# A change to a kernel

A Trainium2 kernel in raw Bass. Each change is traced through the code before it is run; then its result is given, and at the end why.

## The inputs

From the reference program:

~~~python
kernel_name = 'mk_early_fusion_d1_tok_img1024_r4_fcfea9'
~~~

The reference program's inputs, by name, type and shape:

~~~text
x: float32 [32, 3, 96, 96]
txt: float32 [32, 128, 256]
L0_tok_W: float32 [768, 256]
L0_attn_Wq: float32 [256, 256]
L0_attn_bq: float32 [256]
L0_attn_Wk: float32 [256, 256]
L0_attn_bk: float32 [256]
L0_attn_Wv: float32 [256, 256]
L0_attn_bv: float32 [256]
L0_attn_Wo: float32 [256, 256]
L0_attn_bo: float32 [256]
L0_ffn_g_shared: float32 [256]
L0_ffn_W1_s: float32 [2, 256, 1024]
L0_ffn_b1_s: float32 [2, 1024]
L0_ffn_W2_s: float32 [2, 1024, 256]
L0_ffn_b2_s: float32 [2, 256]
L0_ffn_g_routed: float32 [256]
L0_ffn_W1_r: float32 [8, 256, 1024]
L0_ffn_b1_r: float32 [8, 1024]
L0_ffn_W2_r: float32 [8, 1024, 256]
L0_ffn_b2_r: float32 [8, 256]
L0_ffn_centroids: float32 [256, 8]
~~~

## The kernel

This version passes the check below. Parts that the changes do not touch are left out, as marked.

~~~python
import concourse.bass as bass
from concourse import mybir
from contextlib import ExitStack
F32 = mybir.dt.float32
F16 = mybir.dt.float16
BF16 = mybir.dt.bfloat16
I32 = mybir.dt.int32
ACT = mybir.ActivationFunctionType
ALU = mybir.AluOpType
AX = mybir.AxisListType.X
P = 128
BATCH, CHANNELS, IMAGE, PATCH = 32, 3, 96, 16
# ... lines 13 to 19 left out
HEADS, HD = 16, 16
HG = P // HD
# ... lines 22 to 26 left out
def reached(value, n):
    return not isinstance(value, int) or value >= n
# ... lines 29 to 33 left out
def patch_embed(nc, x, W, patches, txt, A, T):
    NT = BATCH * NPATCH // P
    PER = 3
    with ExitStack() as ctx:
# ... lines 38 to 53 left out
        t_done, t_copied, mm_done, h_copied, h_stored = (
            sem("t_done"), sem("t_copied"), sem("mm_done"), sem("h_copied"), sem("h_stored"))
# ... lines 56 to 59 left out
        with nc.Block() as block:
# ... lines 61 to 91 left out
            def _(dve):
# ... lines 93 to 95 left out
                with dve.Fori(0, NT // PER) as r:
                    for u in range(PER):
                        dve.wait_ge(t_done, r * PER + u + 1)
# ... lines 99 to 105 left out
            def _(act):
                for n, y in enumerate(range(1, GRID, 2)):
                    act.wait_ge(plane_in[y], 16)
                    act.activation(dst[:, y], src[:, y], ACT.Copy).then_inc(reordered_a, 1)
                with act.Fori(0, NT // PER) as r:
                    for u in range(PER):
                        act.wait_ge(mm_done, r * PER + u + 1)
                        act.activation(h_out[:, bass.ds(r * PER + u, 1), :].rearrange("p a d -> p (a d)"),
                                       ps[6 + u % 2][:, 0:D], ACT.Copy).then_inc(h_copied, 1)
            @block.tensor
            def _(pe):
                pe.wait_ge(row_in[0], 16)
                pe.wait_ge(tok_w_in, 16)
                for r in range(NT // PER):
                    for u in range(PER):
# ... lines 121 to 127 left out
                        mm.then_inc(t_done, 1)
# ... lines 129 to 134 left out
                            mm = pe.matmul(ps[6 + u % 2][:, 0:D], rowsT[:, u, k * P:(k + 1) * P], w_sb[:, k, :],
                                           start=k == 0, stop=k == FLAT // P - 1)
                        mm.then_inc(mm_done, 1)
def moments_of(dve, stats, mean, squares, gap, sem, count):
    dve.tensor_tensor(gap[:], stats[:, :, 1], stats[:, :, 4], ALU.subtract)
    dve.tensor_tensor(mean[:], stats[:, :, 1], stats[:, :, 4], ALU.add)
    dve.tensor_tensor(squares[:], stats[:, :, 2], stats[:, :, 5], ALU.add).then_inc(sem, 1)
    dve.wait_ge(sem, count + 1)
    dve.tensor_tensor(gap[:], gap[:], gap[:], ALU.mult)
    dve.tensor_scalar(mean[:], mean[:], 0.5, None, ALU.mult).then_inc(sem, 1)
    dve.wait_ge(sem, count + 2)
    dve.scalar_tensor_tensor(squares[:], gap[:], D / 4, squares[:], ALU.mult, ALU.add).then_inc(sem, 1)
    dve.wait_ge(sem, count + 3)
def row_statistics(dve, stats, rows, sem):
    def one(i):
        row = lambda t: t[:, bass.ds(i, 1), :].rearrange("p a d -> p (a d)")
        dve.bn_stats(row(stats), row(rows)).then_inc(sem, 1)
    count = rows.shape[1]
    with dve.Fori(0, count // 4) as i:
        for u in range(4):
            one(4 * i + u)
    for i in range(count // 4 * 4, count):
        one(i)
def attention(nc, A, T, w1s, w2s):
    STEPS = 2 * BATCH
    GD = HG * HD
    PAIRS = HG // 2
    HALF = P // 2
    VW = HD + 1
    HI, LO = 0, 1
    with ExitStack() as ctx:
        sb = lambda n, s, d=F32: ctx.enter_context(nc.sbuf_tensor(n, s, d))
        sem = lambda n: ctx.enter_context(nc.semaphore(n))
        NB = BATCH + 2
        h_text, stats, w_in, b_in, bo = (T[n] for n in ("h_text", "ln_stats", "attn_w_in", "attn_b", "bo"))
        assert h_text.shape[1] == NB
        h_patch = sb("h_patch", [NPATCH, NB, D])
        mean = sb("ln_mean", [P, 2 * NB])
        mean_gap = sb("ln_mean_gap", [P, 2 * NB])
        rstd = sb("ln_rstd", [P, 2 * NB])
        expo = sb("ln_expo", [P, 2 * NB])
        w = sb("attn_w", [P, 4, 2, KD, D], F16)
        big, big_all = sb("attn_big", [P, 7]), sb("attn_big_all", [P, 7])
        power, inv_power = sb("attn_power", [P, 4]), sb("attn_inv_power", [P, 4])
        w_scale, b_scale, back = sb("attn_w_scale", [P, 4]), sb("attn_b_scale", [P, 3]), sb("attn_back", [P, 2])
        head_of = sb("head_of", [P, HG], F16)
        one = sb("attn_one", [P, 2 * KD], F16)
        causal = sb("causal", [P, 4, TEXT], BF16)
        causal_p = sb("causal_p", [P, HG, NPATCH], BF16)
        identb = sb("identb", [P, P], BF16)
        xn = sb("xn", [P, D])
        xn_p = sb("xn_p", [NPATCH, D])
        x = [sb(f"xT{i}", [P, 2, KD, SEQ + 2 * HALF], F16) for i in range(2)]
        qk = [sb(f"qk{i}", [P, 2, 2, SEQ], F16) for i in range(2)]
        kbd = [sb(f"kbd{i}", [P, 2, HG, SEQ], F16) for i in range(2)]
        v_t = [sb(f"v_t{i}", [P, 2, HEADS, VW], F16) for i in range(2)]
        v_p = [sb(f"v_p{i}", [P, 2, HEADS // 2, 2, VW], F16) for i in range(2)]
        e_tt = [sb(f"e_tt{i}", [P, HG, TEXT]) for i in range(2)]
        e_p = [sb(f"e_p{i}", [P, 2, HG, HALF]) for i in range(2)]
        top = sb("top", [P, 2, HG])
        eT_tt = sb("eT_tt", [P, 2, HG, P], F16)
        eT_tp = sb("eT_tp", [P, 2, PAIRS, P], F16)
        eT_pp = sb("eT_pp", [P, 2, PAIRS, NPATCH], F16)
        inv, inv_p = sb("inv", [P, HG]), sb("inv_p", [NPATCH, HG])
        o, o_p = sb("attn_o", [P, D]), sb("attn_o_p", [NPATCH, D])
        oT = sb("attn_oT", [P, 2, KD, SEQ], F16)
        hb = [sb(f"hb{i}", [P, D]) for i in range(2)]
        hb_p = [sb(f"hb_p{i}", [NPATCH, D]) for i in range(2)]
        h2 = [sb(f"h2_{i}", [P, D]) for i in range(2)]
        h2_p = [sb(f"h2_p{i}", [NPATCH, D]) for i in range(2)]
        sc = ctx.enter_context(nc.psum_tensor("at_scores", [P, HG, TEXT], F32))
        sc_p = ctx.enter_context(nc.psum_tensor("at_scores_p", [P, 2, 512], F32))
        turn = [ctx.enter_context(nc.psum_tensor(f"at_turn{i}", [P, 512], F32)) for i in range(2)]
        x_ps, v_ps = (ctx.enter_context(nc.psum_tensor(n, [P, 512], F32)) for n in ("at_x", "at_v"))
        text_out = v_ps[:, 0:2 * HG * VW].rearrange("p (h a c) -> p h a c", h=HG, a=2)
        o_sum = sb("attn_o_sum", [P, HG, HD])
        top_t = sc_p[:, 0, HG * NPATCH:HG * NPATCH + HG]
        w_ps = [sc_p[:, 0], sc_p[:, 1], turn[0][:], turn[1][:]]
        ZROWS = T["xg"].shape[0] // (BATCH // 2)
        assert ZROWS * (BATCH // 2) == T["xg"].shape[0] and ZROWS * D % P == 0
# ... lines 215 to 221 stand in the diff
        with nc.Block() as block:
            @block.sync
            def _(sp):
                sp.dma_start(h_patch[:, 0:BATCH], T["patch_h"].rearrange("(b p) d -> p b d", p=NPATCH)).then_inc(S["rows_in"], 16)
            @block.gpsimd
            def _(g):
                g.memset(h_patch[:, BATCH:], 0.0).then_inc(S["gap_zeroed"], 1)
                g.memset(expo[:], -0.5).then_inc(S["gap_zeroed"], 1)
                g.wait_ge(S["bigs"], 1)
                g.partition_all_reduce(big_all[:], big[:], P, bass.bass_isa.ReduceOp.max).then_inc(S["reduced"], 1)
                def root(n):
                    own = slice(n * NB, (n + 1) * NB)
                    g.wait_ge(S["eps_done"], n + 1)
                    g.tensor_tensor(rstd[:, own], rstd[:, own], expo[:, own], ALU.pow)
                g.wait_ge(S["gap_zeroed"], 2)
                root(0)
                g.memset(zeros[:], 0.0)
                g.memset(causal[:], 0.0)
                g.memset(causal_p[:], 0.0)
                g.memset(head_of[:], 1.0)
                g.memset(one[:], 1.0)
                g.memset(identb[:], 0.0)
                for i in range(2):
                    g.memset(x[i][:], 0.0)
                    g.memset(e_p[i][:], 0.0)
                    g.memset(v_t[i][:, LO], 0.0)
                    g.memset(v_t[i][:, HI], 1.0)
                    last = g.memset(v_p[i][:], 0.0)
                last.then_inc(S["consts_done"], 1)
                g.wait_ge(S["consts_done"], 1)
                g.affine_select(out=causal[:], in_=causal[:], compare_op=ALU.is_ge, fill=MASK,
                                base=0, pattern=[[0, 4], [-1, TEXT]], channel_multiplier=1)
                g.affine_select(out=causal_p[:], in_=causal_p[:], compare_op=ALU.is_ge, fill=MASK,
                                base=0, pattern=[[0, HG], [-1, NPATCH]], channel_multiplier=1)
                g.affine_select(out=identb[:], in_=identb[:], compare_op=ALU.not_equal, fill=1.0,
                                base=0, pattern=[[-1, P]], channel_multiplier=1)
                g.affine_select(out=head_of[:], in_=head_of[:], compare_op=ALU.is_ge, fill=0.0,
                                base=0, pattern=[[-HD, HG]], channel_multiplier=1).then_inc(S["consts_done"], 1)
                g.wait_ge(S["consts_done"], 2)
                g.affine_select(out=head_of[:], in_=head_of[:], compare_op=ALU.is_ge, fill=0.0,
                                base=HD - 1, pattern=[[HD, HG]], channel_multiplier=-1).then_inc(S["consts_done"], 1)
                root(1)
            @block.vector
            def _(dve):
                n_link = [0]
                def link(ins):
                    ins.then_inc(S["chain"], 1)
                    n_link[0] += 1
                    dve.wait_ge(S["chain"], n_link[0])
                def moments(n, count):
                    own = slice(n * NB, (n + 1) * NB)
                    moments_of(dve, stats[:, n], mean[:, own], rstd[:, own], mean_gap[:, own], S["bn_done"], count)
                    dve.tensor_scalar(rstd[:, own], rstd[:, own], 1.0 / D, LN_EPS, ALU.mult, ALU.add).then_inc(S["eps_done"], 1)
                dve.tensor_reduce(big[:, 0:4], w_in[:].rearrange("p n k d -> p n (k d)"), AX, ALU.max, apply_absolute_value=True)
                dve.tensor_reduce(big[:, 4:7], b_in[:], AX, ALU.max, apply_absolute_value=True).then_inc(S["bigs"], 1)
                moments(0, 0)
                dve.wait_ge(S["reduced"], 1)
                link(dve.scalar_tensor_tensor(big_all[:, 0:3], big_all[:, 0:3], float(D), big_all[:, 4:7], ALU.mult, ALU.add))
                dve.tensor_scalar(big_all[:, 0:2], big_all[:, 0:2], 1e-5, None, ALU.max)
                link(dve.tensor_scalar(big_all[:, 2:4], big_all[:, 2:4], 1e-15, None, ALU.max))
                link(dve.tensor_scalar(power[:].bitcast(I32), big_all[:, 0:4].bitcast(I32), 0x7F800000, None, ALU.bitwise_and))
                link(dve.reciprocal(inv_power[:], power[:]))
                dve.tensor_scalar(w_scale[:, 0:3], inv_power[:, 0:3], QKV_SCALE / XA_SCALE, None, ALU.mult)
                dve.tensor_scalar(w_scale[:, 3:4], inv_power[:, 3:4], WO_SCALE, None, ALU.mult)
                dve.tensor_scalar(b_scale[:], inv_power[:, 0:3], QKV_SCALE, None, ALU.mult)
                dve.scalar_tensor_tensor(back[:, 0:1], power[:, 0:1], HD ** -0.5 / QKV_SCALE ** 2, power[:, 1:2], ALU.mult, ALU.mult)
                link(dve.scalar_tensor_tensor(back[:, 1:2], power[:, 2:3], 1 / (QKV_SCALE * WO_SCALE), power[:, 3:4], ALU.mult, ALU.mult))
                link(dve.tensor_tensor(b_in[:], b_in[:], b_scale[:].unsqueeze(2).to_broadcast([P, 3, KD]), ALU.mult))
                dve.wait_ge(S["rows_in"], 16)
                dve.wait_ge(S["gap_zeroed"], 1)
                row_statistics(dve, stats[0:NPATCH, 1], h_patch, S["bn_done"])
                dve.wait_ge(S["bn_done"], 3 + NB)
                moments(1, 3 + NB)
                dve.wait_ge(S["consts_done"], 1)
                for i in range(2):
                    for n in range(2):
                        dve.memset(v_p[i][n * HALF:(n + 1) * HALF, HI, :, n, HD:VW], 1.0)
                for n in range(4):
                    dve.wait_ge(S["w_high"], n + 1)
                    flat = lambda part: w[:, n, part].rearrange("p k d -> p (k d)")
                    dve.scalar_tensor_tensor(flat(LO), w_ps[n], w_scale[:, n:n + 1], flat(HI), ALU.mult, ALU.subtract).then_inc(S["w_low"], 1)
            @block.scalar
            def _(act):
                act.wait_ge(S["chain"], 6)
                for n in range(4):
                    act.wait_ge(S["w_turned"], n + 1)
                    act.activation(w[:, n, HI].rearrange("p k d -> p (k d)"), w_ps[n], ACT.Copy, scale=w_scale[:, n:n + 1]).then_inc(S["w_high"], 1)
# ... lines 309 to 317 left out
        PASSES = ((HI, HI), (HI, LO), (LO, HI))
# ... lines 319 to 338 left out
        def values_of(part, par):
            both = [(v_t[par][:, part, :, 0:HD], v_ps[:, 0:D].rearrange("p (h c) -> p h c", h=HEADS))]
            for n in range(2):
                rows = slice(n * HALF, (n + 1) * HALF)
                src = v_ps[rows, D:2 * D].rearrange("p (j h c) -> p j h c", h=2, c=HD)
                both.append((v_p[par][rows, part, :, n, 0:HD], src[:, :, n, :]))
            return both
        with nc.Block() as block:
            @block.tensor
            def _(pe):
# ... lines 349 to 372 left out
                def turn_text(q, projected):
                    for n in range(2):
# ... lines 375 to 378 left out
                        mm.then_inc(S["t_done"], 1)
                def turn_patches(q):
# ... lines 381 to 383 left out
                    mm.then_inc(S["t_done"], 1)
# ... lines 385 to 388 left out
                    mm.then_inc(S["t_done"], 1)
                def attend_text(par, g):
                    for h in range(HG):
                        pe.matmul(text_out[:, h, :, :], eT_tt[:, HI, h, :], v_t[par][:, :, g * HG + h, :], start=h == 0, stop=False)
                        pe.matmul(text_out[:, h, HI, :], eT_tt[:, LO, h, :], v_t[par][:, HI, g * HG + h, :], start=False, stop=False)
                def attend_patches(par, g):
# ... lines 395 to 398 left out
                    for j in range(PAIRS):
                        pair = slice(2 * j, 2 * j + 2)
                        values = v_p[par][:, :, g * PAIRS + j].rearrange("p a h c -> p h a c")
                        pe.matmul(text_out[:, pair, :, :], eT_tp[:, HI, j, :], values, start=False, stop=False)
                        mm = pe.matmul(text_out[:, pair, HI, :], eT_tp[:, LO, j, :], values[:, :, HI, :], start=False, stop=j == PAIRS - 1)
                    mm.then_inc(S["o_done"], 1)
                def turn_o():
# ... lines 406 to 409 left out
                    mm.then_inc(S["ot_done"], 1)
                def out_project():
# ... lines 412 to 414 left out
                    mm.then_inc(S["wo_done"], 1)
                def patch_scores(s, q):
                    pe.wait_ge(S["kbd_ready"], s + 1)
                    if reached(s, 1):
                        pe.wait_ge(S["shifted"], s)
# ... lines 420 to 422 left out
                    product(out[1], lambda a: qk[q][:, 0, a, 0:P], lambda c: kbd[q][:, c, :, PAT], False).then_inc(S["s_done"], 1)
                def text_scores(q):
                    for heads in QUADS:
                        pe.matmul(sc[:, heads, :], identb[:], causal[:], start=True, stop=False)
                        product(sc[:, heads, :], lambda a: qk[q][:, 0, a, TXT], lambda c: kbd[q][:, c, heads, TXT], False).then_inc(S["s_done"], 1)
                def step(s, b, u, i, live=True):
                    g, a, q = u % 2, s - 2, u % 2
                    lagged = reached(s, 2) and not (isinstance(s, int) and s >= STEPS + 2)
                    if lagged:
                        pe.wait_ge(S["exp_done"], a + 1)
                        turn_text(q, b - 1 if g == 1 and reached(b, 2) else None)
                    if reached(s, 3):
                        pe.wait_ge(S["o_ready"], s - 2)
                    if g == 0 and reached(b, 2):
                        turn_o()
                    if g == 1 and live:
                        pe.wait_ge(S["x_doubled"], b + 1)
                        values((u // 2) % 2)
                    if live:
                        pe.wait_ge(S["x_lo"], b + 1 + g)
                        pe.wait_ge(S["qk_lo"], s + 1)
                        queries_keys((u + 1) // 2 % 2, (u + 1) % 2)
                        patch_scores(s, q)
                    if lagged:
                        pe.wait_ge(S["t_lo"], ROUNDS * a + 2)
                        turn_patches(q)
                    if live:
                        text_scores(q)
                    if lagged:
                        pe.wait_ge(S["t_lo"], ROUNDS * a + 4)
                    if g == 0 and reached(b, 2):
                        pe.wait_ge(S["ot_lo"], b - 1)
                        out_project()
                    if lagged:
                        if g == 0:
                            pe.wait_ge(S["v_lo"], b)
                        elif live:
                            pe.wait_ge(S["v_lo"], b + 1)
                        attend_text((u // 2 + 1) % 2, g)
                        attend_patches((u // 2 + 1) % 2, g)
                    if g == 0 and live:
                        pe.wait_ge(S["qk_lo"], s + 2)
                        turn_xn(b + 1)
                turn_xn(0)
                pe.wait_ge(S["x_lo"], 1)
                queries_keys(0, 0)
                run(pe, step, lambda s, b, u: step(s, b, u, 0, False))
            @block.scalar
            def _(act):
                def turned_high(a, n):
                    act.wait_ge(S["t_done"], ROUNDS * a + n + 1)
                    to, src = turned(HI, n)
                    act.activation(to, src, ACT.Copy, scale=E_SCALE).then_inc(S["t_hi"], 1)
                def exponential(t):
                    return act.activation(t, t, ACT.Exp, scale=back[0:t.shape[0], 0:1])
                def x_high(b, par):
                    act.wait_ge(S["xt_done"], b + 1)
                    act.activation(x[par][:, HI, :, 0:SEQ], x_ps[:, 0:KD * SEQ].rearrange("p (k c) -> p k c", k=KD),
                                   ACT.Copy, scale=XA_SCALE).then_inc(S["x_hi"], 1)
                def qk_high(s, q):
                    act.wait_ge(S["qk_done"], s + 1)
                    for n in range(2):
                        last = act.activation(qk[q][:, n, HI, :], x_ps[:, n * SEQ:(n + 1) * SEQ], ACT.Identity, bias=b_in[:, n, q:q + 1])
                    last.then_inc(S["qk_hi"], 1)
                def step(s, b, u, i, live=True):
                    g, a = u % 2, s - 2
                    lagged = reached(s, 2) and not (isinstance(s, int) and s >= STEPS + 2)
                    if lagged:
                        turned_high(a, 0)
                        turned_high(a, 1)
                    if g == 0 and reached(b, 2):
                        act.wait_ge(S["ot_done"], b - 1)
                        for k in range(KD):
                            last = act.activation(oT[:, HI, k], v_ps[:, k * SEQ:(k + 1) * SEQ], ACT.Identity, bias=b_in[:, 2, k:k + 1])
                        last.then_inc(S["ot_hi"], 1)
                    if g == 1 and live:
                        act.wait_ge(S["v_done"], b + 1)
                        for to, src in values_of(HI, u // 2 % 2):
                            last = act.activation(to, src, ACT.Copy)
                        last.then_inc(S["v_hi"], 1)
                    if live:
                        qk_high(s + 1, (u + 1) % 2)
                    exp = reached(s, 1) and (live or u == 0)
                    if exp:
                        act.wait_ge(S["shifted"], s)
                        exponential(exponents((u + 1) % 2)[0])
                    if lagged:
                        turned_high(a, 2)
                        turned_high(a, 3)
                    if exp:
# ... lines 513 to 518 stand in the diff
                qk_high(0, 0)
                run(act, step, lambda s, b, u: step(s, b, u, 0, False))
            @block.gpsimd
            def _(g):
                def blocks(s, q):
                    g.wait_ge(S["qk_lo"], s + 1)
                    for part in (HI, LO):
                        last = g.tensor_tensor(kbd[q][:, part], qk[q][:, 1, part].unsqueeze(1).to_broadcast([P, HG, SEQ]),
                                               head_of[:].unsqueeze(2).to_broadcast([P, HG, SEQ]), ALU.mult)
                    last.then_inc(S["kbd_ready"], 1)
                def normed(b):
                    row = lambda t: t[:, bass.ds(b, 1), :].rearrange("p a d -> p (a d)")
                    sets = ((xn, h_text, b, P), (xn_p, h_patch, NB + b, NPATCH))
                    for out, src, col, n in sets:
                        last = g.tensor_tensor(out[:], row(src), mean[0:n, bass.ds(col, 1)].to_broadcast([n, D]), ALU.subtract)
                    last.then_inc(S["centred"], 1)
                    g.wait_ge(S["centred"], b + 1)
                    for out, _, col, n in sets:
                        last = g.tensor_tensor(out[:], out[:], rstd[0:n, bass.ds(col, 1)].to_broadcast([n, D]), ALU.mult)
                    last.then_inc(S["xn_ready"], 1)
                def doubled(b, par):
                    g.wait_ge(S["x_lo"], b + 1)
                    t = x[par][:].rearrange("p a k c -> p (a k) c")
                    per = [P, 2 * KD, 2, NPATCH]
                    g.tensor_tensor(t[:, :, SEQ:].rearrange("p a (n c) -> p a n c", n=2)[:, :, :, 0:NPATCH],
                                    t[:, :, PAT].unsqueeze(2).to_broadcast(per),
                                    one[:].unsqueeze(2).unsqueeze(3).to_broadcast(per), ALU.mult).then_inc(S["x_doubled"], 1)
                def step(s, b, u, i):
                    blocks(s + 1, (u + 1) % 2)
                    if u % 2 == 0:
                        doubled(b + 1, (u // 2 + 1) % 2)
                    else:
                        g.wait_ge(S["xt_done"], b + 2)
                        normed(b + 2)
                        if reached(b, 2):
                            g.wait_ge(S["h2_ready"], b - 1)
                        row = lambda t: t[:, bass.ds(b, 1), :].rearrange("p a d -> p (a d)")
                        g.tensor_tensor(hb[u // 2][:], row(h_text), bo[:], ALU.add)
                        g.tensor_tensor(hb_p[u // 2][:], row(h_patch), bo[0:NPATCH], ALU.add).then_inc(S["hb_ready"], 1)
                normed(0)
                doubled(0, 0)
                g.wait_ge(S["xt_done"], 1)
                normed(1)
                blocks(0, 0)
                run(g, step, lambda s, b, u: None)
            @block.vector
            def _(dve):
                def low(to, src, high, factor=None, bias=None):
                    if bias is not None:
                        return dve.scalar_tensor_tensor(to, src, bias, high, ALU.add, ALU.subtract)
                    return dve.scalar_tensor_tensor(to, src, factor, high, ALU.mult, ALU.subtract)
                def turned_low(a, n):
                    dve.wait_ge(S["t_hi"], ROUNDS * a + n + 1)
                    (to, src), (high, _) = turned(LO, n), turned(HI, n)
                    low(to, src, high, E_SCALE).then_inc(S["t_lo"], 1)
                def x_low(b, par):
                    dve.wait_ge(S["x_hi"], b + 1)
                    low(x[par][:, LO, :, 0:SEQ], x_ps[:, 0:KD * SEQ].rearrange("p (k c) -> p k c", k=KD),
                        x[par][:, HI, :, 0:SEQ], XA_SCALE).then_inc(S["x_lo"], 1)
                def qk_low(s, q):
                    dve.wait_ge(S["qk_hi"], s + 1)
                    for n in range(2):
                        last = low(qk[q][:, n, LO, :], x_ps[:, n * SEQ:(n + 1) * SEQ], qk[q][:, n, HI, :], bias=b_in[:, n, q:q + 1])
                    last.then_inc(S["qk_lo"], 1)
                by_patches = sc_p[:, :, 0:HG * NPATCH].rearrange("p r (h k) -> p r h k", h=HG)
                def largest_patches(s):
                    dve.wait_ge(S["s_done"], 3 * s + 1)
                    dve.tensor_reduce(top[:], by_patches, AX, ALU.max)
                def largest_text(s):
                    for n, heads in enumerate(QUADS):
                        dve.wait_ge(S["s_done"], 3 * s + 2 + n)
                        last = dve.tensor_reduce(top_t[:, heads], sc[:, heads, :], AX, ALU.max)
                    last.then_inc(S["maxed"], 1)
                    dve.wait_ge(S["maxed"], 2 * s + 1)
                    dve.tensor_tensor(top[:, 0], top[:, 0], top_t, ALU.max).then_inc(S["maxed"], 1)
                def shift(s, q):
                    dve.wait_ge(S["maxed"], 2 * s + 2)
                    dve.tensor_tensor(e_tt[q][:], sc[:], top[:, 0].unsqueeze(2).to_broadcast([P, HG, TEXT]), ALU.subtract)
                    dve.tensor_tensor(e_p[q][:, :, :, 0:NPATCH], by_patches, top[:].unsqueeze(3).to_broadcast([P, 2, HG, NPATCH]),
                                      ALU.subtract).then_inc(S["shifted"], 1)
                def divide(a, g):
# ... lines 600 to 611 stand in the diff
                    last.then_inc(S["o_ready"], 1)
                def residual(b, par, old):
                    dve.wait_ge(S["wo_done"], b + 1)
                    dve.wait_ge(S["hb_ready"], b + 1)
                    if reached(old, 1):
                        dve.wait_ge(h2_stored[par], 32 * old)
                    dve.scalar_tensor_tensor(h2[par][:], turn[1][:, 0:D], back[:, 1:2], hb[par][:], ALU.mult, ALU.add)
                    dve.scalar_tensor_tensor(h2_p[par][:], turn[1][0:NPATCH, D:2 * D], back[0:NPATCH, 1:2], hb_p[par][:],
                                             ALU.mult, ALU.add).then_inc(S["h2_ready"], 1)
                def step(s, b, u, i, live=True):
                    g, a = u % 2, s - 2
                    lagged = reached(s, 2) and not (isinstance(s, int) and s >= STEPS + 2)
                    if reached(s, 1) and (live or u == 0):
                        shift(s - 1, (u + 1) % 2)
                    if lagged:
                        turned_low(a, 0)
                        turned_low(a, 1)
                    if g == 1 and live:
                        dve.wait_ge(S["v_hi"], b + 1)
                        for (to, src), (high, _) in zip(values_of(LO, u // 2 % 2), values_of(HI, u // 2 % 2)):
                            last = dve.tensor_tensor(to, src, high, ALU.subtract)
                        last.then_inc(S["v_lo"], 1)
                    if g == 0 and reached(b, 2):
                        dve.wait_ge(S["ot_hi"], b - 1)
                        for k in range(KD):
                            last = low(oT[:, LO, k], v_ps[:, k * SEQ:(k + 1) * SEQ], oT[:, HI, k], bias=b_in[:, 2, k:k + 1])
                        last.then_inc(S["ot_lo"], 1)
                    if live:
                        qk_low(s + 1, (u + 1) % 2)
                        largest_patches(s)
                    if lagged:
                        turned_low(a, 2)
                        turned_low(a, 3)
                    if live:
                        largest_text(s)
                    if g == 0 and reached(b, 2):
                        residual(b - 2, u // 2 % 2, i - 1)
                    if lagged:
                        divide(a, g)
                    if g == 0 and live:
                        x_low(b + 1, (u // 2 + 1) % 2)
                x_low(0, 0)
                qk_low(0, 0)
                run(dve, step, lambda s, b, u: step(s, b, u, BATCH // 2, False))
            @block.sync
            def _(sp):
                shared_and_zeros(sp, A, T, w1s, w2s, zeros, S["shared_in"], S["rest_zeroed"])
                with sp.Fori(0, BATCH // 2) as i:
                    sp.dma_start(T["xg"][bass.ds(i * ZROWS, ZROWS), :].rearrange("r d -> (r d)").rearrange("(p q) -> p q", p=P), zeros[:]).then_inc(S["zeroed"], 16)
                    for par in range(2):
                        b = 2 * i + par
                        sp.wait_ge(S["h2_ready"], b + 1)
                        sp.dma_start(T["h2"][bass.ds(b * SEQ + NPATCH, TEXT), :], h2[par][:]).then_inc(h2_stored[par], 16)
                        sp.dma_start(T["h2"][bass.ds(b * SEQ, NPATCH), :], h2_p[par][:]).then_inc(h2_stored[par], 16)
                for par in range(2):
                    sp.wait_ge(h2_stored[par], 16 * BATCH)
                sp.wait_ge(S["zeroed"], 16 * (BATCH // 2))
                sp.wait_ge(S["rest_zeroed"], 32)
                sp.wait_ge(S["shared_in"], 16 * 2 * SHARED)
def shared_and_zeros(sp, A, T, w1, w2, zeros, shared_in, rest_zeroed):
    for e in range(SHARED):
        sp.dma_start(w1[:, e].rearrange("p n k c -> p (n k c)").bitcast(F32).rearrange("p (k c) -> p k c", k=KD),
                     A["W1_s"][e].rearrange("(k p) c -> p k c", p=P)).then_inc(shared_in, 16)
        sp.dma_start(w2[:, e].rearrange("p n j d -> p (n j d)").bitcast(F32).rearrange("p (j d) -> p j d", j=HJ),
                     A["W2_s"][e].rearrange("(j p) d -> p j d", p=P)).then_inc(shared_in, 16)
    for name in ("xn", "base"):
        rest = T[name][TOKENS:, :]
        sp.dma_start(rest.rearrange("(p q) d -> p (q d)", p=P), zeros[:, 0:rest.shape[0] * D // P]).then_inc(rest_zeroed, 16)
EXPERTS, SHARED, TOP = 8, 2, 2
HID = 1024
HJ = HID // P
TILE = 256
BLK = TILE // P
NT = (TOP * TOKENS + EXPERTS * (TILE - 1)) // TILE
GROUPS = -(-TOKENS // TILE)
RMS_EPS = 1.1920929e-07
X_SCALE = 1024.0
def router(nc, A, T, w1s, w2s):
    with ExitStack() as ctx:
        sb = lambda n, s, d=F32: ctx.enter_context(nc.sbuf_tensor(n, s, d))
# ... lines 692 to 708 left out
        before, ones = sb("r_before", [P, P]), sb("r_ones", [P, P])
# ... lines 710 to 725 left out
        S = {n: ctx.enter_context(nc.semaphore(n)) for n in names}
        xn_stored = [ctx.enter_context(nc.semaphore(f"xn_stored{i}")) for i in range(RING)]
        with nc.Block() as block:
# ... lines 729 to 774 left out
            def _(pe):
# ... lines 776 to 779 left out
                def turn(t, v):
                    u = v % 2
                    pe.wait_ge(S["xn_ready"], t + 1)
                    if reached(t, 2):
# ... lines 784 to 787 left out
                def logits(t, u):
                    pe.wait_ge(S["xT_ready"], t + 1)
                    if reached(t, 2):
# ... lines 791 to 811 left out
            def _(act):
# ... lines 813 to 817 left out
                def turned(t, u):
                    act.wait_ge(S["turned"], t + 1)
                    act.activation(xT[u][:].rearrange("p k c -> p (k c)"), ps[u][:, 0:D], ACT.Copy).then_inc(S["xT_ready"], 1)
                def scaled(t, u):
                    act.wait_ge(S["logits_done"], t + 1)
                    act.activation(rest[:, bass.ds(t, 1), :].rearrange("p a e -> p (a e)"), ps[2 + u][:, 0:EXPERTS],
                                   ACT.Copy, scale=inv_r[:, bass.ds(t, 1)]).then_inc(S["scaled"], 1)
# ... lines 825 to 945 left out
class Weights:
# ... lines 947 to 958 left out
        self.S = {n: ctx.enter_context(nc.semaphore(n + which)) for n in
                  "gain_in topped chain bigs reduced scaled staged hi_done lo_done".split()}
# ... lines 961 to 965 left out
    def load(self, sp, e, second):
        for part in range(self.PARTS):
# ... lines 968 to 973 left out
            elif reached(e, 1):
# ... lines 975 to 999 left out
        S, top, big, count = self.S, self.top, self.big, self.count
# ... lines 1001 to 1008 left out
        S, big_all, power, scale = self.S, self.big_all, self.power, self.scale
# ... lines 1010 to 1031 left out
    def stage(self, act, e):
        if e == 0:
            act.wait_ge(self.S["scaled"], 1)
        for part in range(self.PARTS):
            _, factor, _ = self.halves(e, part)
            act.activation(self.raw[e * self.PARTS + part][:], whole(self.w1, self.w2, e, part), ACT.Copy, scale=factor).then_inc(self.S["staged"], 1)
    def high(self, act, e, part):
        src, factor, to = self.halves(e, part)
        if self.held:
            act.wait_ge(self.S["staged"], self.PARTS * (e + 1))
            act.activation(to(0), self.raw[e * self.PARTS + part][:], ACT.Copy).then_inc(self.S["hi_done"], 1)
# ... lines 1043 to 1046 left out
        act.activation(to(0), src, ACT.Copy, scale=factor).then_inc(self.S["hi_done"], 1)
# ... lines 1048 to 1058 left out
def experts(nc, A, T, w1s, w2s, w1r, w2r, out):
    HI, LO = 0, 1
# ... lines 1061 to 1079 left out
    with ExitStack() as ctx:
# ... lines 1081 to 1100 left out
        S = {n: sem(n) for n in ("row_in base_in b2_in x_turned xh_ready xl_ready h_done gelu_done h_ready staged "
                                 "y_done y_ready stored first_added added").split()}
# ... lines 1103 to 1113 left out
        with nc.Block() as block:
# ... lines 1115 to 1218 left out
            def _(pe):
# ... lines 1220 to 1225 left out
                def up(n, t, w1_at, cols=TILE):
                    pe.wait_ge(S["xl_ready"], t + 1)
                    for p in range(4):
                        if reached(n, 1):
                            pe.wait_ge(S["gelu_done"], 4 * n + p - 3)
                        for j2 in range(2):
                            o = pair[p][:, j2, 0:cols]
                            col = slice((2 * p + j2) * P, (2 * p + j2 + 1) * P)
                            for k in range(KD):
                                pe.matmul(o, w1_at(HI, k, col), xh[:, k, 0:cols], start=k == 0, stop=False)
                                pe.matmul(o, w1_at(HI, k, col), xl[:, k, 0:cols], start=False, stop=False)
                                mm = pe.matmul(o, w1_at(LO, k, col), xh[:, k, 0:cols], start=False, stop=k == KD - 1)
                        mm.then_inc(S["h_done"], 1)
                def down(n, q, t, w2_at, first, last, count=BLK):
                    pe.wait_ge(S["h_ready"], 4 * n + 4)
                    if first and reached(t, 1):
                        pe.wait_ge(S["y_ready"], t)
                    for j in range(HJ):
                        for b in range(count):
                            o, col = y_ps[:, b, :], slice(b * P, (b + 1) * P)
                            pe.matmul(o, hh[q][:, j, col], w2_at(HI, j), start=first and j == 0 and b == 0, stop=False)
                            pe.matmul(o, hh[q][:, j, col], w2_at(LO, j), start=False, stop=False)
# ... lines 1248 to 1270 left out
                def shared_tile(t, n):
                    for u in range(SHARED):
                        shared_unit(n + u, u, t, (lambda: last_shared(n - 1, t - 1)) if reached(t, 1) else None)
# ... lines 1274 to 1299 left out
            def _(act):
                def split(t):
                    act.wait_ge(S["x_turned"], t + 1)
                    act.activation(xh[:].rearrange("p k c -> p (k c)"), t_ps[:].rearrange("p k c -> p (k c)"), ACT.Copy, scale=X_SCALE).then_inc(S["xh_ready"], 1)
                def gelus(n, bias_of, scale, cols=TILE):
                    for p in range(4):
                        act.wait_ge(S["h_done"], 4 * n + p + 1)
                        if reached(n, 1) or p >= 2:
# ... lines 1308 to 1342 left out
            def _(dve):
# ... lines 1344 to 1390 left out
                def shared_tile(t, n, extra=None):
                    for u in range(SHARED):
# ... lines 1393 to 1395 left out
                        elif reached(t, 1):
# ... lines 1397 to 1541 left out
~~~

## The check

Each version is built for the chip and then run in the instruction-level simulator with its race detector on. The run must end, and the outputs must be finite and agree with the reference within bounds. A version can fail by a data race, a semaphore race, a deadlock, NaN or inf, wrong values, a read of memory that it has not written, or a refusal by the build. The simulator fills memory that was never written with NaN and refuses most reads of bytes that still belong to an earlier tile.

## Change 1, to the kernel above

~~~diff
--- before.py
+++ after.py
@@ -215,7 +215,7 @@
         zeros = sb("attn_zeros", [P, ZROWS * D // P])
         names = ("rows_in gap_zeroed centred zeroed rest_zeroed shared_in w_turned w_high w_low bn_done eps_done consts_done "
                  "bigs reduced chain xn_ready xt_done x_hi x_lo x_doubled qk_done qk_hi qk_lo kbd_ready v_done v_hi v_lo "
-                 "s_done maxed shifted exp_done t_done t_hi t_lo o_done inverted o_ready ot_done ot_hi ot_lo wo_done "
+                 "s_done maxed shifted exp_done t_done t_hi t_lo o_done o_low inverted o_ready ot_done ot_hi ot_lo wo_done "
                  "hb_ready h2_ready").split()
         S = {n: sem(n) for n in names}
         h2_stored = [sem(f"h2_stored{i}") for i in range(2)]
@@ -513,6 +513,11 @@
                         for t in exponents((u + 1) % 2)[1:]:
                             last = exponential(t)
                         last.then_inc(S["exp_done"], 1)
+                    if lagged:
+                        act.wait_ge(S["o_done"], a + 1)
+                        if reached(a, 1):
+                            act.wait_ge(S["o_ready"], a)
+                        act.activation(o_sum[:], text_out[:, :, LO, 0:HD], ACT.Copy).then_inc(S["o_low"], 1)
                     if g == 0 and live:
                         x_high(b + 1, (u // 2 + 1) % 2)
                 x_high(0, 0)
@@ -600,12 +605,11 @@
                     dve.wait_ge(S["o_done"], a + 1)
                     patch_out = v_ps[0:NPATCH, 2 * HG * VW:3 * HG * VW].rearrange("p (h c) -> p h c", c=VW)
                     sets = ((o, inv, o_sum[:], P), (o_p, inv_p, patch_out[:, :, 0:HD], NPATCH))
+                    dve.wait_ge(S["o_low"], a + 1)
                     dve.reciprocal(inv[:], text_out[:, :, HI, HD])
                     dve.reciprocal(inv_p[:], patch_out[:, :, HD])
-                    dve.tensor_copy(o_sum[:], text_out[:, :, LO, 0:HD]).then_inc(S["inverted"], 1)
-                    dve.wait_ge(S["inverted"], 2 * a + 1)
                     dve.tensor_tensor(o_sum[:], text_out[:, :, HI, 0:HD], o_sum[:], ALU.add).then_inc(S["inverted"], 1)
-                    dve.wait_ge(S["inverted"], 2 * a + 2)
+                    dve.wait_ge(S["inverted"], a + 1)
                     for out, r, src, n in sets:
                         last = dve.tensor_tensor(out[:, g * GD:(g + 1) * GD].rearrange("p (h c) -> p h c", h=HG), src,
                                                  r[:].unsqueeze(2).to_broadcast([n, HG, HD]), ALU.mult)
~~~

### Trace

1. The hunks, in order.
 - Names: adds one semaphore, `o_low`.
 - Scalar `step`: when `lagged`, it waits `o_done >= a + 1`. If `reached(a, 1)`, it also waits `o_ready >= a`. It then copies `text_out[:, :, LO, 0:HD]` (bank of `v_ps`) to SBUF `o_sum` and increments `o_low`.
 - Vector `divide`: drops the `tensor_copy` and its wait on `inverted`, adds a wait `o_low >= a + 1`, and changes the second `inverted` target from `2 * a + 2` to `a + 1`.

2. Counts of `inverted`. One increment per `divide` remains, on the add. At a=0 the wait is 1, at a=30 it is 31, at a=63 it is 64. The printed lines hold no other user of the name. Lines 319 to 338 are left out. The counts agree.

3. Counts of `o_low`. Scalar and vector define `lagged` with the same expression, and `divide` also stands under it. With STEPS = 64, s runs from 2 to 65 for both, so a runs from 0 to 63. Both engines also run the closing steps with `live` False, and the new block does not depend on `live` or `exp`. At s=65, `exp` is false, yet the copy still happens. Each wait has its increment.

4. Can the scalar wait on `o_done` close a cycle? At s=2 (a=0, b=1, g=0), PE needs these before `attend_patches`:
 - `exp_done >= 1`, given by scalar step 1;
 - `x_lo >= 2` from step 0, and `qk_lo >= 3`, whose high half is `qk_high(2, ...)` in the opening or step 1;
 - `shifted >= 2` from vector's first action in step 2;
 - `t_lo >= 4`, needing scalar `turned_high(0, 3)`, which stands before the new wait;
 - `v_lo >= 1`, from step 1.
 Nothing in that list follows the new wait on scalar.

5. An odd middle step, s=31 (a=29, b=15, g=1). PE needs `v_lo >= 16`, so scalar's `v_hi` of this step, which is earlier. It needs `x_lo >= 17`, whose `x_high(16)` was in step 30, after that step's copy. That copy needed `o_done >= 29` from PE step 30 and `o_ready >= 28` from vector step 29. At even s=30, PE needs `ot_lo >= 14`, whose `ot_hi` also precedes the new wait. Scalar's following `x_high` waits for `turn_xn`, which PE issues after attending anyway.

6. Does the vector side close one? `divide(a)` waits on `o_low` last in the step except for `x_low`. What PE needs for `attend_patches(a)` from vector, `t_lo`, `v_lo`, `ot_lo`, `qk_lo`, `shifted`, `x_lo` and `o_ready` among them, comes earlier. The scalar wait `o_ready >= a` is met by `divide(a - 1)` in the previous vector step, which needs `o_low >= a`, given by the previous scalar step. At a=1 that is `o_ready >= 1` after `o_low >= 1`. No ring. Four lines inside `attend_patches` (395 to 398) are left out.

7. Is `o_sum` overwritten while vector reads it? The last reader in `divide(a - 1)` is the first multiply in `for out, r, src, n in sets`. `o_ready` rides on the later multiply, and the Trainium skill's TensorE page gives VectorE as strict FIFO. `act.wait_ge(S["o_ready"], a)` closes it. For a=0 there is no earlier reader. With symbolic s, `reached` is true, so the wait is kept.

8. PSUM bank of `v_ps`: the skill's PSUM page makes even two reads by different engines a collision. Scalar reads after `o_done >= a + 1`. Vector's `v_lo` and `ot_lo` reads are before that, because PE waits for those values before attending. Vector's reciprocals and add come after `o_low >= a + 1`, carried by the activation itself. The wait precedes the reciprocals, not merely the add, so the reads never overlap.

9. Can PE write that bank during the copy? After `o_done` PE does `turn_xn`, then `turn_text` of step s+1, before `pe.wait_ge(S["o_ready"], s - 2)`. Their bodies are left out; the consumer of `xt_done` reads `x_ps`. At step s+1 the wait asks a+1, which follows `o_low` through vector. Later `turn_o` and `values` therefore follow the scalar read, just as they follow the vector reads.

10. Read-after-write inside `divide`. `inv` and `inv_p` are written before the add that increments `inverted`; completion in order makes `inverted >= a + 1` cover them and the in-place `o_sum`. The scalar-written `o_sum` is guarded by `o_low`.

11. Operands and values. The source is [128, 8, 16] fp32 in PSUM and the destination [128, 8, 16] fp32 in SBUF, legal for ScalarE. Copy with no scale keeps the sum. The add has one PSUM input, as the PSUM page demands. `LO` is index 1, as before. No space grows.

12. The riskiest new access is the scalar read of the `v_ps` bank next to vector's reciprocals, closed by `dve.wait_ge(S["o_low"], a + 1)` ahead of them. The reuse of `o_sum` is closed by the `o_ready` wait. Nothing found fails, so a pass is forecast.

Verdict before the run: it passes the check (chance of passing: 92 in 100).

### Result

The version passed the check. It also gave the right result on a Trainium2 chip.

## Why change 1 passed

A near version failed with a data race:

~~~text
PsumBankConflict: PSUM bank conflict (core 0): Activation READ(at_v) and the earlier DVE READ(at_v) both use PSUM bank 7, partitions 0-31, and nothing orders them: the earlier instruction is DVE instruction #159 and engine Activation is only synchronized with DVE instructions through #154.
Prior Instruction I-2588 : DVE Reciprocal out=[dt.float32@inv_p_set:[[8, 36], [1, 8]]] in=[dt.float32@at_v_set+288:[[512, 36], [17, 8]]] 
Current Instruction I-2019 : ACT Activation wait:S[o_done]>=1 out=[dt.float32@attn_o_sum_set:[[128, 128], [1, 128]]] in=[dt.float32@at_v_set+17:[[512, 128], [34, 8], [1, 16]], 0, 1, 0] func=ActivationFunctionType.Copy  update:S[o_low]++1
~~~

From that version to this one:

~~~diff
--- before.py
+++ after.py
@@ -606,7 +606,7 @@
                     patch_out = v_ps[0:NPATCH, 2 * HG * VW:3 * HG * VW].rearrange("p (h c) -> p h c", c=VW)
                     sets = ((o, inv, o_sum[:], P), (o_p, inv_p, patch_out[:, :, 0:HD], NPATCH))
+                    dve.wait_ge(S["o_low"], a + 1)
                     dve.reciprocal(inv[:], text_out[:, :, HI, HD])
                     dve.reciprocal(inv_p[:], patch_out[:, :, HD])
-                    dve.wait_ge(S["o_low"], a + 1)
                     dve.tensor_tensor(o_sum[:], text_out[:, :, HI, 0:HD], o_sum[:], ALU.add).then_inc(S["inverted"], 1)
                     dve.wait_ge(S["inverted"], a + 1)
~~~

The change moves the read of `text_out[:, :, LO, 0:HD]` from the vector engine to the scalar engine, so two engines now read the bank of `v_ps` after the same `o_done` increment. The PSUM page gives the rule: two engines on one bank and quadrant collide, reads against reads included.

`dve.wait_ge(S["o_low"], a + 1)` keeps them apart. It stands before both reciprocals, and `o_low` is incremented by the scalar activation itself, so the vector engine touches the bank only once that read has completed.

In the near version the wait stood after the reciprocals and guarded the add but not them. Its message names the pair: DVE `Reciprocal` into `inv_p`, reading `at_v`, against the ACT `Activation` that waits `S[o_done]>=1` and updates `S[o_low]`, on bank 7, partitions 0-31. Both had only `o_done` behind them. In the kernel before the change, the copy and the reciprocals were all vector instructions, so no second engine read there.

The other new hazard, scalar overwriting `o_sum` while the vector multiply reads it, is closed by `act.wait_ge(S["o_ready"], a)`: `o_ready` is incremented by the last multiply of the previous `divide`. The version also gave the right result on the chip.

The trace in hindsight. The forecast was right. Step 8 decided it, saying that the wait precedes the reciprocals, "not merely the add"; the near version's message confirms exactly that pair. Step 7 closes the `o_sum` reuse. Steps 4 to 6 could not see lines 395 to 398 inside `attend_patches`, and step 9 rested on left-out bodies of `turn_xn` and `turn_text`; step 2 could not see lines 319 to 338. The pass settles those doubts for the simulator's check; the chip run gave the right result too.

To carry over. When a PSUM read moves to another engine, check that every read of that bank and quadrant left on the old engine, not only the consumer of the moved result, is ordered with the moved read: before it, or behind the new engine's completion semaphore.
